# A change to a kernel

A Trainium2 kernel in raw Bass. Each change is traced through the code before it is run; then its result is given, and at the end why.

## The inputs

From the reference program:

~~~python
kernel_name = 'mk_gps_d4_gnn_r16_1f8160'
~~~

The reference program's inputs, by name, type and shape:

~~~text
x: float32 [3125, 256]
src: int32 [50000]
dst: int32 [50000]
edge_weight: float32 [50000]
L0_gnn_W: float32 [256, 256]
L0_gnn_att_src: float32 [4, 64]
L0_gnn_att_dst: float32 [4, 64]
L0_gnn_bias: float32 [256]
L0_gnn_gamma: float32 [256]
L0_gnn_beta: float32 [256]
L0_mix_w_qkv: float32 [256, 768]
L0_mix_b_qkv: float32 [768]
L0_mix_kln_g: float32 [32]
L0_mix_kln_b: float32 [32]
L0_mix_vln_g: float32 [32]
L0_mix_vln_b: float32 [32]
L0_mix_w1: float32 [256, 256]
L0_mix_b1: float32 [256]
L0_mix_w2: float32 [256, 256]
L0_mix_b2: float32 [256]
L0_ffn_gate_w: float32 [256, 8]
L0_ffn_gate_b: float32 [8]
L0_ffn_W1: float32 [8, 256, 512]
L0_ffn_b1: float32 [8, 512]
L0_ffn_W2: float32 [8, 512, 256]
L0_ffn_b2: float32 [8, 256]
L1_gnn_c1_w1: float32 [256, 256]
L1_gnn_c1_b1: float32 [256]
L1_gnn_c1_w2: float32 [256, 256]
L1_gnn_c1_b2: float32 [256]
L1_gnn_c1_g: float32 [256]
L1_gnn_c1_b: float32 [256]
L1_gnn_bn1_g: float32 [256]
L1_gnn_bn1_b: float32 [256]
L1_gnn_c2_w1: float32 [256, 256]
L1_gnn_c2_b1: float32 [256]
L1_gnn_c2_w2: float32 [256, 256]
L1_gnn_c2_b2: float32 [256]
L1_gnn_c2_g: float32 [256]
L1_gnn_c2_b: float32 [256]
L1_gnn_bn2_g: float32 [256]
L1_gnn_bn2_b: float32 [256]
L1_mix_W_qkv: float32 [256, 384]
L1_mix_W_out: float32 [128, 256]
L1_mix_b_out: float32 [256]
L1_ffn_Wg: float32 [256, 8]
L1_ffn_bg: float32 [8]
L1_ffn_bias: float32 [8]
L1_ffn_W1: float32 [8, 256, 512]
L1_ffn_b1: float32 [8, 512]
L1_ffn_W2: float32 [8, 512, 256]
L1_ffn_b2: float32 [8, 256]
L2_gnn_W: float32 [256, 256]
L2_gnn_att_src: float32 [8, 32]
L2_gnn_att_dst: float32 [8, 32]
L2_gnn_bias: float32 [256]
L2_gnn_gamma: float32 [256]
L2_gnn_beta: float32 [256]
L2_mix_W_qkv: float32 [256, 768]
L2_mix_b_qkv: float32 [768]
L2_mix_W_out: float32 [256, 256]
L2_mix_b_out: float32 [256]
L2_ffn_attention_mask: float32 [8, 1, 1, 256]
L2_ffn_wr: float32 [256, 1]
L2_ffn_br: float32 [1]
L2_ffn_w1: float32 [256, 1024]
L2_ffn_b1: float32 [1024]
L2_ffn_w2: float32 [1024, 256]
L2_ffn_b2: float32 [256]
L3_gnn_W1: float32 [256, 512]
L3_gnn_b1: float32 [512]
L3_gnn_W2: float32 [512, 512]
L3_gnn_b2: float32 [512]
L3_gnn_W3: float32 [512, 256]
L3_gnn_b3: float32 [256]
L3_mix_wq: float32 [256, 256]
L3_mix_wk: float32 [256, 256]
L3_mix_wv: float32 [256, 256]
L3_mix_wo: float32 [256, 256]
L3_mix_bo: float32 [256]
L3_mix_ln_k_g: float32 [64]
L3_mix_ln_k_b: float32 [64]
L3_mix_ln_v_g: float32 [64]
L3_mix_ln_v_b: float32 [64]
L3_ffn_Wr: float32 [256, 8]
L3_ffn_br: float32 [8]
L3_ffn_ln_g: float32 [8, 256]
L3_ffn_ln_b: float32 [8, 256]
L3_ffn_W1: float32 [8, 256, 1024]
L3_ffn_b1: float32 [8, 1024]
L3_ffn_W2: float32 [8, 1024, 256]
L3_ffn_b2: float32 [8, 256]
~~~

## The kernel

This version passes the check below. Parts that the changes do not touch are left out, as marked.

~~~python
import numpy as np
import concourse.bass as bass
from concourse import mybir
from contextlib import ExitStack
F32 = mybir.dt.float32
BF16 = mybir.dt.bfloat16
U16 = mybir.dt.uint16
I32 = mybir.dt.int32
ALU = mybir.AluOpType
ACT = mybir.ActivationFunctionType
AX = mybir.AxisListType.X
N, D, E = 3125, 256, 50000
P, T = 125, 25
# ... lines 14 to 26 left out
    def put(self, name, *key, by=1):
        v = self.value[name] = self.value.get(name, 0) + by
        assert v < 32000, name
        if key:
            self.steps[key] = (name, v)
        return self.sem(name), by
    def land(self, name, *key):
        return self.put(name, *key, by=16)
    def of(self, *key):
        name, v = self.steps.get(key, ("none", 1))
        return self.sem(name), v
    def last(self, name):
        return self.sem(name), self.value[name]
class Banks:
    def __init__(self, aps):
        self.aps, self.where = aps, {}
# ... lines 43 to 47 left out
    def take(self, *key, lo=0, hi=8):
        self.n += 1
        i = lo + self.n % (hi - lo)
        before, self.held[i], self.where[key] = self.held[i], key, i
        return self.aps[i], before
    def of(self, *key):
        return self.aps[self.where.get(key, 0)]
class Count:
# ... lines 56 to 59 left out
    memset = iota = affine_select = dma_start = indirect_dma_start = drain = wait_ge = then_inc = __call__
    def value_load(self, *a, **k):
        return 0
def bcast(v, n, k=1):
    s = list(v.shape)
    return v.unsqueeze(k).broadcast_to(s[:k] + [n] + s[k:])
def rows(v, n):
    return v.rearrange("(t p) f -> p t f", p=n)
def program(nc, inp, out):
    ctx = ExitStack()
    book = Book(lambda name: ctx.enter_context(nc.semaphore(name)))
    put, land, of, last = book.put, book.land, book.of, book.last
    arena = ctx.enter_context(nc.sbuf_tensor("arena", [128, WORDS], F32))
    banks = Banks([ctx.enter_context(nc.psum_tensor(f"bank{i}", [128, 512], F32)) for i in range(8)])
    def at(off, *dims, p=P, dt=F32):
        n = int(np.prod(dims))
        words = n if dt in (F32, I32) else (n + 1) // 2
        assert off + words <= WORDS, (off, words)
        v = arena[0:p, off:off + words]
        if dt != F32:
            v = v.bitcast(dt)
            v = v[:, 0:n]
        if len(dims) == 2:
            v = v.rearrange("p (a b) -> p a b", a=dims[0])
        elif len(dims) == 3:
            v = v.rearrange("p (a b c) -> p a b c", a=dims[0], b=dims[1])
        return v
    def dd(name, shape, dt=F32):
        return nc.dram_tensor(name, shape, dt, kind="Internal").ap()
    def vec_n(name):
        src = inp[name] if len(inp[name].shape) == 1 else inp[name].rearrange("a b -> (a b)")
# ... lines 91 to 102 left out
    X = at(X0, T, D)
    XN = at(XN0, T, D)
    XT = at(S0, 2, N, p=128)
    ident = at(K0, 128, p=128)
# ... lines 107 to 116 left out
    PV = SM + 250
    SLOTS, NT = 256, 32
    upper = at(PV, P)
# ... lines 120 to 123 left out
    MAGIC = 12582912.0
    XNT, SUM = dd("XNT", [N + 256, D]), dd("SUM", [N + 256, D])
    ROW = dd("ROW", [T, P])
    zeros, nowhere = at(PV + 367, 128, p=128), at(PV + 495, 1, p=128)
    def consts_pool(e):
        e.memset(zeros, 0.0).then_inc(*put("const"))
        e.memset(ident, 0.0).then_inc(*put("const"))
        e.memset(ones, 1.0).then_inc(*put("const"))
        e.memset(upper, 1.0).then_inc(*put("const"))
# ... lines 133 to 135 left out
        e.affine_select(out=ident, in_=ident, compare_op=ALU.not_equal, fill=1.0, base=0, pattern=[[-1, 128]],
                        channel_multiplier=1).then_inc(*put("const"))
        e.affine_select(out=tri, in_=ones[0:P, 0:P], compare_op=ALU.is_gt, fill=0.0, base=0, pattern=[[-1, P]],
                        channel_multiplier=1).then_inc(*put("const"))
        e.affine_select(out=upper, in_=upper, compare_op=ALU.is_gt, fill=0.0, base=0, pattern=[[1, P]],
                        channel_multiplier=-1).then_inc(*put("const"))
        for m, c in ((bmask32, 32), (bmask64, 64)):
            v = m.rearrange("p (b c) -> p b c", c=c)
            e.affine_select(out=v, in_=v, compare_op=ALU.is_ge, fill=0.0, base=0, pattern=[[-c, 128 // c], [0, c]],
                            channel_multiplier=1).then_inc(*put("const"))
            e.wait_ge(*last("const"))
            e.affine_select(out=v, in_=v, compare_op=ALU.is_ge, fill=0.0, base=c - 1,
                            pattern=[[c, 128 // c], [0, c]], channel_multiplier=-1).then_inc(*put("const"))
        for e8 in range(8):
            e.memset(iota8[:, e8:e8 + 1], float(8 - e8)).then_inc(*put("const"))
        e.iota(iota128.bitcast(I32), pattern=[[1, 128]], base=0, channel_multiplier=0).then_inc(*put("const"))
        e.iota(nowhere.bitcast(I32), pattern=[[1, 1]], base=N + 1, channel_multiplier=1).then_inc(*put("const"))
        e.iota(place1.bitcast(I32), pattern=[[1, 1]], base=1, channel_multiplier=1).then_inc(*put("const"))
        e.iota(kti, pattern=[[1, NT]], base=0, channel_multiplier=0).then_inc(*put("const", "consts"))
    def consts_dve(e):
        e.wait_ge(*of("consts"))
        e.tensor_copy(iota128, iota128.bitcast(I32)).then_inc(*put("const_v"))
        e.tensor_copy(nowhere, nowhere.bitcast(I32)).then_inc(*put("const_v"))
        e.tensor_copy(place1, place1.bitcast(I32)).then_inc(*put("const_v"))
# ... lines 160 to 168 stand in the diff
                *land("clear", "clear"))
        e.wait_ge(*of("clear"))
    HALVES = ((0, 13), (13, 25))
    def norm_tiles_dve(e, g, src, dst, by=None):
        for i, (t0, t1) in enumerate(HALVES):
            for t in range(t0, t1):
                if by:
                    e.wait_ge(*of(*by(t)))
                ins = e.bn_stats(st6[:, t, :], src[:, t, :])
# ... lines 178 to 189 left out
            for t in range(t0, t1):
                if t % 2 == 0:
                    e.tensor_scalar(dst[:, t, :], src[:, t, :], mv[:, t, 0:1], rs[:, t:t + 1], ALU.subtract,
                                    ALU.mult).then_inc(*put("norm_v", g, "tile", t))
    def norm_tiles_act(e, g, src, dst):
        for i, (t0, t1) in enumerate(HALVES):
# ... lines 196 to 198 left out
            for t in range(t0, t1):
                if t % 2:
                    e.activation(dst[:, t, :], src[:, t, :], ACT.Identity, bias=rs2[:, t:t + 1],
                                 scale=rs[:, t:t + 1]).then_inc(*put("norm_s", g, "tile", t))
    def turn_pe(e, g, src, ready):
# ... lines 204 to 214 left out
    def turn_dve(e, g, dst):
        for c, (n0, w) in enumerate(CH):
            e.wait_ge(*of(g, "turn", c, 0))
            e.tensor_copy(dst[:, 0, n0:n0 + w], banks.of(g, "turned", c, 0)[:, 0:w]).then_inc(
                *put("turn_v", g, "turned", c, 0))
    def turn_act(e, g, dst):
        for c, (n0, w) in enumerate(CH):
            e.wait_ge(*of(g, "turn", c, 1))
            e.activation(dst[:, 1, n0:n0 + w], banks.of(g, "turned", c, 1)[:, 0:w], ACT.Copy).then_inc(
# ... lines 224 to 232 left out
    def lin_n_pe(e, g, srcT, k, W, f, tiles, f0=0, bias=None, sem="lin_p"):
# ... lines 234 to 244 left out
    def add_x_dve(e, g, t, sem):
        e.wait_ge(*of(g, "mm", t))
        e.tensor_tensor(X[:, t, :], banks.of(g, "out", t)[0:P, 0:D], X[:, t, :], ALU.add).then_inc(
# ... lines 248 to 269 left out
    def heads_dve(e, g, heads, tmp, bias=None):
# ... lines 271 to 282 left out
        def centre(u):
# ... lines 284 to 289 left out
            e.tensor_reduce(s1, vv, AX, ALU.add).then_inc(*put("heads_v"))
# ... lines 291 to 293 left out
            e.tensor_tensor(vv, vv, bcast(s1, c, 2), ALU.subtract).then_inc(*put("heads_v", g, "centred", u))
        def spread(u):
            v, vv, tt, tv, s1, s2, s3, gg, bb = unit_of(u, heads, tmp)
            e.wait_ge(*of(g, "squared", u))
            e.tensor_reduce(s2, tv, AX, ALU.add).then_inc(*put("heads_v", g, "summed", u))
            e.wait_ge(*last("heads_v"))
            e.tensor_scalar(s2, s2, 1.0 / c, 1e-5, ALU.mult, ALU.add).then_inc(*put("heads_v", g, "spread", u))
        def scale(u):
# ... lines 302 to 305 left out
            e.tensor_tensor(vv, vv, bcast(s3, c, 2), ALU.mult).then_inc(*put("heads_v"))
            e.wait_ge(*last("heads_v"))
            e.tensor_tensor(vv, vv, bcast(gg, n), ALU.mult).then_inc(*put("heads_v"))
            e.wait_ge(*last("heads_v"))
            e.tensor_tensor(vv, vv, bcast(bb, n), ALU.add).then_inc(*put("heads_v", g, "headed", u))
# ... lines 311 to 321 left out
    def heads_act(e, g, heads, tmp, bias=False):
        def make(t0):
            for k in range(2):
                for t in range(t0, min(T, t0 + 5)):
                    if t % 2 and not bias:
                        e.wait_ge(*of(g + "kv"[k], "mm", t))
                        e.activation((kN, vN)[k][:, t, :], banks.of(g + "kv"[k], "out", t)[0:P, 0:D],
                                     ACT.Copy).then_inc(*put("heads_s", g + "kv"[k], "out", t))
# ... lines 330 to 349 left out
        for t0 in range(0, T, 5):
# ... lines 351 to 389 left out
    def queries_act(e, g, ci, bq=None):
        n0, w = CH[ci]
        for oo in range(2):
# ... lines 393 to 399 left out
            else:
                ins = e.activation(qc[ci % 2][:, oo, 0:w], banks.of(g, "q", ci, oo)[:, 0:w], ACT.Identity,
                                   bias=bq[:, oo:oo + 1])
# ... lines 403 to 409 left out
    def l0_mix_sp(e):
        for i, name in enumerate(("wq0", "wk0", "wv0")):
            e.dma_start(mixW[i], mat(inp[name])).then_inc(*land("mix_w"))
# ... lines 413 to 447 left out
    def l0_mix_act(e):
        g = "m0"
        heads_act(e, g, 8, XN, bias=True)
        for ci, (n0, w) in enumerate(CH):
            queries_act(e, g, ci, m0bq)
            for oo in range(2):
# ... lines 454 to 456 left out
                e.activation(m0hc[ci % 2][:, oo, 0:w], banks.of(g, "h", ci, oo)[:, 0:w], ACT.Gelu,
                             bias=m0b1[:, oo:oo + 1]).then_inc(*put("mix_s", g, "h", ci, oo))
# ... lines 459 to 552 left out
        ps, before = banks.take(g, "ctx")
# ... lines 554 to 658 left out
    def l2_mix_pe(e):
# ... lines 660 to 681 left out
        ps, before = banks.take(g, "norms")
# ... lines 683 to 687 left out
        for ci, (n0, w) in enumerate(CH):
# ... lines 689 to 693 left out
            for oo in range(2):
# ... lines 695 to 697 left out
                for kk in range(4):
                    lhs = (m2kv[:, kk, oo * 128:(oo + 1) * 128] if kk < 2
# ... lines 700 to 714 left out
    def l2_mix_act(e):
        g = "m2"
        def take(x, dst):
            for t in range(T):
                if t % 2:
                    e.wait_ge(*of(g + x, "mm", t))
                    if x == "v":
                        e.wait_ge(*of(g, "turn", len(CH) - 1, 1))
                    e.activation(dst[:, t, :], banks.of(g + x, "out", t)[0:P, 0:D], ACT.Copy).then_inc(
                        *put("mix_s", g + x, "out", t))
# ... lines 725 to 746 left out
        for ci, (n0, w) in enumerate(CH):
            i = ci % 2
            for oo in range(2):
# ... lines 750 to 752 left out
                e.activation(m2vc[i][:, oo, 0:w], banks.of(g, "at", ci, oo)[:, 0:w], ACT.Identity,
                             bias=m2bvt[:, oo:oo + 1]).then_inc(*put("mix_s", g, "at", ci, oo))
# ... lines 755 to 758 left out
        def take(x, dst, f):
            for t in range(T):
                if t % 2 == 0:
                    e.wait_ge(*of(g + x, "mm", t))
                    if x == "v" and t == 0:
                        e.wait_ge(*of(g, "turn", len(CH) - 1, 1))
                    e.tensor_tensor(dst[:, t, :], banks.of(g + x, "out", t)[0:P, 0:D], m2b[:, f:f + D],
                                    ALU.add).then_inc(*put("mix_v", g + x, "out", t))
# ... lines 767 to 825 left out
    def settle(e, ins, sem, *key):
        ins.then_inc(*put(sem, *key))
        e.wait_ge(*last(sem))
# ... lines 829 to 880 left out
        for t0 in range(0, T, 5):
# ... lines 882 to 901 left out
        for i, t0 in enumerate(range(0, T, 5)):
# ... lines 903 to 931 left out
        ps, before = banks.take(g, "logits")
# ... lines 933 to 941 left out
        for key, lhs in (("R", upper), ("TO", ones[0:P, 0:P])):
# ... lines 943 to 947 left out
        ps, before = banks.take(g, "rows_")
# ... lines 949 to 996 left out
    def moe_act(e, m):
# ... lines 998 to 1002 left out
        for k in range(NT):
            b1 = m.W[k % 3][:, 2 * m.hid + m.hp * D:2 * m.hid + m.hp * D + m.hp]
            for oo in range(m.hp):
# ... lines 1006 to 1008 left out
                e.activation(m.H[k % 2][:, oo, :], banks.of(g, "h", k, oo)[:, 0:SLOTS], m.fn,
                             bias=b1[:, oo:oo + 1]).then_inc(*put("moe_a", g, "h", k, oo))
    def moe_top2(e, m, V):
        src = V
        for r in range(2):
            dst, top = ((m.sel, m.m1), (m.o1, m.x1))[r]
# ... lines 1015 to 1019 left out
            if r == 0:
                settle(e, e.scalar_tensor_tensor(out=m.V2, in0=m.sel, scalar=-3e38, in1=V, op0=ALU.mult, op1=ALU.add),
                       "moe_v")
                src = m.V2
        settle(e, e.tensor_tensor(m.V2, m.sel, m.o1, ALU.add), "moe_v", m.g, "picked")
    def moe_dve(e, m):
# ... lines 1026 to 1028 left out
        ps = banks.of(g, "logits")[0:P, 0:200].rearrange("p (t e) -> p t e", e=8)
# ... lines 1030 to 1070 left out
        settle(e, e.scalar_tensor_tensor(out=m.R, in0=bcast(m.st, T), scalar=float(SLOTS), in1=m.R, op0=ALU.mult,
                                         op1=ALU.add), "moe_v")
# ... lines 1073 to 1079 left out
        settle(e, e.scalar_tensor_tensor(out=m.slo, in0=m.shi, scalar=-128.0, in1=m.sl, op0=ALU.mult, op1=ALU.add), "moe_v")
        shi, slo, wi = (v.rearrange("p i t -> p (i t)") for v in (m.shi, m.slo, m.wi))
        e.wait_ge(*of(g, "table"))
        e.tensor_tensor(m.lo1, bcast(iota128[0:P, :], 2 * T), bcast(slo, 128, 2), ALU.is_equal).then_inc(*put("moe_v"))
        e.tensor_tensor(m.hi1, bcast(iota128[0:P, 0:64], 2 * T), bcast(shi, 64, 2), ALU.is_equal).then_inc(*put("moe_v"))
# ... lines 1085 to 1095 left out
        ps = banks.of(g, "rows_")
        e.wait_ge(*of(g, "partmm", 1))
        e.tensor_scalar(m.rno, ps[:, 0:64], 1.0, None, ALU.subtract).then_inc(*put("moe_v"))
        e.wait_ge(*last("moe_v"))
        settle(e, e.scalar_tensor_tensor(out=m.rid, in0=ps[:, 64:128], scalar=float(P), in1=m.rno, op0=ALU.mult, op1=ALU.add),
               "moe_v")
# ... lines 1102 to 1107 left out
        for i in range(3):
            e.tensor_tensor(m.part1[i], m.hi1, bcast(m.wb[i].rearrange("p i t -> p (i t)"), 64, 2), ALU.mult).then_inc(
# ... lines 1110 to 1145 left out
        for i, t0 in enumerate(range(0, T, 5)):
# ... lines 1147 to 1159 left out
    def l2_ffn_sp(e):
# ... lines 1161 to 1163 left out
        vec_t(e, f2b1, inp["L2_ffn_b1"]).then_inc(*land("half_w"))
        e.dma_start(f2b2, vec_n("L2_ffn_b2")).then_inc(*land("half_w"))
        e.dma_start(f2W1, mat(inp["L2_ffn_w1"])).then_inc(*land("half_w"))
        e.dma_start(f2W2, mat(inp["L2_ffn_w2"])).then_inc(*land("half_w", "f2", "loads"))
# ... lines 1168 to 1170 left out
        e.dma_start(f2row, row_of(0, 0, N).partition_broadcast(P)).then_inc(*land("row", "f2", "row"))
    def l2_ffn_pe(e):
        g = "f2"
        ps, before = banks.take(g, "w")
# ... lines 1175 to 1182 left out
        ps, before = banks.take(g, "wT")
# ... lines 1184 to 1186 left out
        e.transpose(ps[0:T, 0:P], f2wN, ident[0:P, 0:P]).then_inc(*put("half_p", g, "wTmm"))
# ... lines 1188 to 1208 left out
    def l2_ffn_act(e):
        g = "f2"
        for ci, (n0, w) in enumerate(CH):
            for oo in range(8):
# ... lines 1213 to 1215 left out
                e.activation(f2H[ci % 2][:, oo, 0:w], banks.of(g, "h", ci, oo)[:, 0:w], ACT.Gelu_apprx_tanh,
                             bias=f2b1[:, oo:oo + 1]).then_inc(*put("half_s", g, "h", ci, oo))
    def l2_ffn_dve(e):
# ... lines 1219 to 1225 left out
        e.tensor_tensor(X, X, XN, ALU.add).then_inc(*put("half_v"))
        e.wait_ge(*of(g, "row"))
        n = 0
        for ci, (n0, w) in enumerate(CH):
            t0, t1 = n0 // P, (n0 + w) // P
            for t in range(t0, t1):
                sc, lo, hi = f2wN[:, t:t + 1], t * P, (t + 1) * P
                e.wait_ge(*last("half_v"))
                if t:
                    e.tensor_scalar(f2jk[:, 0:lo], f2row[:, 0:lo], sc, None, ALU.is_ge, ALU.add,
                                    accum_out=f2r[:, 0, t:t + 1]).then_inc(*put("half_v"))
                e.wait_ge(*last("half_v"))
                e.tensor_scalar(f2jk[:, lo:N], f2row[:, lo:N], sc, None, ALU.is_gt, ALU.add,
                                accum_out=f2r[:, 1, t:t + 1]).then_inc(*put("half_v"))
                e.wait_ge(*last("half_v"))
                e.scalar_tensor_tensor(out=f2jk[:, lo:hi], in0=f2row[:, lo:hi], scalar=sc, in1=tri, op0=ALU.is_equal,
# ... lines 1242 to 1248 left out
            for t in range(t0, t1):
                y = f2Y[n % 2]
                n += 1
                e.wait_ge(*of(g, "ymm", t))
                settle(e, e.tensor_tensor(y, banks.of(g, "y", t)[0:P, 0:D], f2b2, ALU.add), "half_v", g, "y", t)
                e.scalar_tensor_tensor(out=X[:, t, :], in0=y, scalar=f2cf[:, t:t + 1], in1=X[:, t, :], op0=ALU.mult,
                                       op1=ALU.add).then_inc(*put("half_v", g, "x", "done", t))
# ... lines 1256 to 1262 stand in the diff
    sRf, sRb = at(Q0 + 2496, 512, p=ROWS), at(Q0 + 3008, 512, p=ROWS)
    sB = [at(Q0 + 3520 + ROWS * i, ROWS, p=8) for i in range(4)]
    ncnt, nempty, ndinv = at(Q0 + 3936, T), at(Q0 + 3961, T), at(Q0 + 3986, T)
    J128 = at(Q0 + 4011, 128, p=128)
# ... lines 1267 to 1300 stand in the diff
        e.affine_select(out=J128, in_=J128, compare_op=ALU.not_equal, fill=1.0, base=-127, pattern=[[1, 128]],
                        channel_multiplier=1).then_inc(*put("prep_g", "p", "J"))
        for b in range(NB):
            if b % PB == 0:
                e.wait_ge(*of("p", "address", b // PB))
                if b == 0:
                    e.wait_ge(*of("p", "padded"))
            if b > 7:
                e.wait_ge(*of("p", "moved", b - 8))
            e.indirect_dma_start(out=REC[:, :], out_offset=bass.IndirectOffsetOnAxis(ap=ADR[:, b:b + 1], axis=0),
# ... lines 1311 to 1335 stand in the diff
            ps, before = banks.take("p", ("lrow", "trow")[i])
            if before:
                e.wait_ge(*of(*before))
            for q in range(4):
                ins = e.transpose(ps[0:100, q * 125:(q + 1) * 125], src[:, q * 100:(q + 1) * 100], ident[0:P, 0:P])
            ins.then_inc(*put("prep_p", "p", "rowmm", i))
        e.wait_ge(*of("p", "st"))
        for c in range(NB // 20):
# ... lines 1344 to 1347 left out
            for j in range(20):
                ins = e.matmul(ps[0:P, j * T:(j + 1) * T], pSL[c % 2][:, j, :], pST[:, c * 20 + j, :], start=True, stop=True)
            ins.then_inc(*put("prep_p", "p", "histmm", c))
        e.wait_ge(*of("p", "count"))
        for key, lhs in (("tot", ones[0:P, :]), ("up", upper)):
            ps, before = banks.take("p", key)
# ... lines 1354 to 1398 stand in the diff
            e.activation(pROW[i].rearrange("p q c -> p (q c)"), banks.of("p", key)[0:100, 0:500], ACT.Copy).then_inc(
                *put("prep_s", "p", key))
        for c in range(NB // 20):
            e.wait_ge(*of("p", "histmm", c))
            if c == 0:
                e.wait_ge(*of("p", "hb"))
            e.activation(pHB[:, :, 1 + c * 20:21 + c * 20], banks.of("p", "hist", c)[0:P, 0:500].rearrange(
# ... lines 1406 to 1418 stand in the diff
            settle(e, e.tensor_copy(v, v.bitcast(I32)), "prep_v")
# ... lines 1420 to 1443 stand in the diff
                e.wait_ge(*of("p", "histmm", c - 2))
            elif c == 0:
                e.wait_ge(*of("p", "padded"))
            e.tensor_tensor(pSL[c % 2], bcast(iotaL[0:P, :], 20), bcast(pL[:, c * 20:(c + 1) * 20], P, 2),
                            ALU.is_equal).then_inc(*put("prep_v", "p", "sl", c))
        e.wait_ge(*of("p", "hist", NB // 20 - 1))
        settle(e, e.tensor_reduce(ncnt, pHB[:, :, 1:NB + 1], AX, ALU.add), "prep_v", "p", "count")
        e.tensor_scalar(nempty, ncnt, 0.0, None, ALU.is_equal).then_inc(*put("prep_v"))
        e.tensor_scalar(ndinv, ncnt, 1.0, None, ALU.add).then_inc(*put("prep_v", "p", "deg"))
# ... lines 1453 to 1455 left out
        settle(e, e.tensor_scalar(pNCH, pNCH, MAGIC, None, ALU.add), "prep_v")
        settle(e, e.tensor_scalar(pNCH, pNCH, MAGIC, None, ALU.subtract), "prep_v")
        settle(e, e.tensor_tensor_scan(pCS, ones[:, 0:T], pNCH, 0.0, ALU.mult, ALU.add), "prep_v")
        e.wait_ge(*of("p", "upmm"))
        settle(e, e.tensor_copy(pUP[0:P, :], banks.of("p", "up")[0:P, 0:T]), "prep_v", "p", "up")
        settle(e, e.tensor_tensor(pTOT, pCS, pNCH, ALU.subtract), "prep_v")
        settle(e, e.scalar_tensor_tensor(out=pBASE[0:P, :], in0=pTOT[0:P, :], scalar=128.0, in1=pUP[0:P, :], op0=ALU.mult,
                                         op1=ALU.add), "prep_v")
# ... lines 1464 to 1502 stand in the diff
        settle(e, e.tensor_scalar(etid, pSLOT_K, pCS[:, 0:1], None, ALU.is_ge), "prep_v")
        for t in range(1, T - 1):
            settle(e, e.scalar_tensor_tensor(out=etid, in0=pSLOT_K, scalar=pCS[:, t:t + 1], in1=etid, op0=ALU.is_ge,
                                             op1=ALU.add), "prep_v")
        settle(e, e.tensor_scalar(eTK, etid[0:T, :], iotaP[0:T, :], None, ALU.is_equal), "prep_v", "p", "tiles")
    r0 = XN0
    rREC = at(r0, KC, 6, p=128)
    rDST, rPREV, rNEXT = (at(r0 + 2496 + 512 * i, 512, p=ROWS) for i in range(3))
    rROW = [at(r0 + 4032 + 256 * i, 512, p=ROWS, dt=BF16) for i in range(3)]
    rNEb = at(r0 + 4800, KC, p=128)
# ... lines 1513 to 1519 stand in the diff
        e.dma_start(DSTR[:, 512 * ROWS + 1:512 * ROWS + 2], rEDGE[:, 1:2]).then_inc(*land("order_e"))
        e.wait_ge(*of("o", "row", 3))
        e.dma_start(DSTR[:, 1:512 * ROWS + 1].rearrange("o (r j) -> (o r) j", j=512), rDST).then_inc(
            *land("order_e", "o", "dst"))
        e.wait_ge(*of("o", "dst"))
# ... lines 1525 to 1527 left out
        for i, dst in enumerate((SLR, STR, DLR)):
            e.wait_ge(*of("o", "row", i))
            e.dma_start(dst, rROW[i]).then_inc(*land("order_r", "o", "rows"))
        e.wait_ge(*of("o", "rows"))
        e.wait_ge(*of("o", "near"))
    def order_pe(e):
        e.wait_ge(*of("o", "rec"))
        v = rREC.rearrange("p (r g) c -> p g r c", g=4)
        for i, c in enumerate((3, 4, 1, 5)):
# ... lines 1537 to 1539 left out
            for g in range(4):
                ins = e.transpose(ps[0:ROWS, g * 128:(g + 1) * 128], v[:, g, :, c], ident[:, :])
            ins.then_inc(*put("order_p", "o", "rowmm", i))
        for i, (key, src) in enumerate((("first", rPREV), ("neb", rNEXT))):
# ... lines 1544 to 1547 left out
            for g in range(4):
                ins = e.transpose(ps[:, g * ROWS:(g + 1) * ROWS], src[:, g * 128:(g + 1) * 128], ident[0:ROWS, 0:ROWS])
            ins.then_inc(*put("order_p", "o", key + "mm"))
        ps, before = banks.take("o", "rb")
# ... lines 1552 to 1559 left out
        ps, before = banks.take("o", "ends2")
# ... lines 1561 to 1566 left out
    def order_act(e):
        for i in range(3):
            e.wait_ge(*of("o", "rowmm", i))
            e.activation(rROW[i], banks.of("o", "row", i)[0:ROWS, :], ACT.Copy).then_inc(*put("order_s", "o", "row", i))
    def order_dve(e):
# ... lines 1572 to 1574 left out
        e.tensor_copy(eidx, rREC[:, :, 0]).then_inc(*put("order_v"))
        e.tensor_copy(edl, rREC[:, :, 1]).then_inc(*put("order_v"))
        e.tensor_copy(ew, rREC[:, :, 2]).then_inc(*put("order_v"))
# ... lines 1578 to 1585 left out
        for key, dst in (("first", efirst), ("neb", rNEb)):
# ... lines 1587 to 1591 left out
        for i, src in enumerate((sRf, sRb)):
            e.tensor_copy(rB[2 * i], src[:, 0:1].broadcast_to([ROWS, 8])).then_inc(*put("order_v"))
# ... lines 1594 to 1614 left out
    def pass_begin_dve(e, m):
        e.memset(m.acc, 0.0).then_inc(*put("pass_v"))
        e.tensor_scalar(etidi, etid, float(m.full), None, ALU.mult).then_inc(*put("pass_v"))
# ... lines 1618 to 1626 left out
    def pass_pe(e, m):
        for k in range(KC):
# ... lines 1629 to 1631 left out
            e.wait_ge(*of(m.g, "onehot", k))
# ... lines 1633 to 1635 left out
            else:
                e.wait_ge(*of(m.g, "rows", k))
            e.matmul(ps[0:P, 0:m.full], m.S[k % SRING], m.G[k % RING], start=True, stop=True).then_inc(
                *put("pass_p", m.g, "summed", k))
    def pass_act(e, m):
        for k in range(KC):
            if k >= RING:
                e.wait_ge(*of(m.g, "summed", k - RING))
            e.activation(m.G[k % RING][:, m.width:m.full], m.extra[:, k, :], ACT.Copy).then_inc(
                *put("pass_s", m.g, "extra", k))
    def pass_dve(e, m):
        offs = []
        def onehot(k):
            if k < KC:
# ... lines 1650 to 1656 left out
                ins.then_inc(*put("pass_v", m.g, "onehot", k))
        def weigh(k):
            c = m.width // m.heads
            v = m.G[k % RING][:, 0:m.width].rearrange("p (h c) -> p h c", c=c)
            e.wait_ge(*of(m.g, "rows", k))
            e.tensor_tensor(v, v, bcast(m.factor[:, k, :], c, 2), ALU.mult).then_inc(*put("pass_v", m.g, "weighed", k))
# ... lines 1663 to 1718 left out
    def source_sp(e, a):
        e.dma_start(a.W, mat(inp[a.pre + "_W"])).then_inc(*land("gat_w"))
# ... lines 1721 to 1723 left out
        for t0 in range(0, T, 5):
            e.wait_ge(*of(a.g, "out", t0 + 4))
            e.wait_ge(*of(a.g, "out", t0 + 3))
            e.dma_start(rows(a.table, P)[:, t0:t0 + 5, :], a.h1[:, t0:t0 + 5].rearrange("p t h c -> p t (h c)")).then_inc(
# ... lines 1728 to 1732 left out
    def source_act(e, a):
        for t in range(T):
            if t % 2:
                e.wait_ge(*of(a.g, "mm", t))
                e.activation(a.h1[:, t, :, 0:a.C], banks.of(a.g, "out", t)[0:P, 0:D].rearrange("p (h c) -> p h c", c=a.C),
                             ACT.Copy).then_inc(*put("gat_s", a.g, "out", t))
# ... lines 1739 to 1750 left out
        for att, dst in zip(a.att, (a.asN, a.adN)):
# ... lines 1752 to 1757 left out
        settle(e, e.scalar_tensor_tensor(out=a.slN, in0=a.slN, scalar=0.2, in1=a.slN, op0=ALU.mult, op1=ALU.max), "gat_v")
    def logits_sp(e, a):
        for i in range(KC // 16):
            for j, src in enumerate((SLR, DLR, STR)):
                if i > 1:
                    e.wait_ge(*of(a.g, "looked", i - 2))
                e.dma_start(a.pieces[i % 2][j], src.rearrange("r j -> (r j)")[i * 2048:(i + 1) * 2048].partition_broadcast(
                    (P, P, T)[j])).then_inc(*land("logit_p%d" % (i % 2), a.g, "piece", i))
    def logits_pe(e, a):
# ... lines 1767 to 1769 left out
        for q in range(6 * H // 6):
# ... lines 1771 to 1774 left out
            for u in range(6):
                j, s = (6 * q + u) // 3, u % 3
                src = (a.hi, a.mid, a.lo)[s][1 + j // H][:, j % H, :]
# ... lines 1778 to 1825 left out
        for i, src in enumerate((a.asN, a.adN, a.slN)):
# ... lines 1827 to 1868 left out
        settle(e, e.scalar_tensor_tensor(out=a.as_, in0=a.as_, scalar=0.2, in1=a.as_, op0=ALU.mult, op1=ALU.max), "logit_v")
# ... lines 1870 to 1931 left out
    def largest_dve(e, a):
# ... lines 1933 to 1940 left out
        for i in range(2):
# ... lines 1942 to 1957 left out
            src = banks.of(a.g, "in", 2 if i else 0)[0:ROWS, 0:H]
# ... lines 1959 to 1994 left out
        settle(e, e.scalar_tensor_tensor(out=den, in0=v[:, :, :, C], scalar=a.eps, in1=exs, op0=ALU.add, op1=ALU.add),
               "join_v")
# ... lines 1997 to 2013 left out
        for t0 in range(0, T, 5):
# ... lines 2015 to 2038 left out
        for t0 in range(0, T, 5):
# ... lines 2040 to 2057 left out
    def conv_pe(e, g, src, wa, wb, bias, ready=None):
# ... lines 2059 to 2061 left out
        lin_n_pe(e, g, src, 2, wa, D, range(T), bias=bias[0:1, :], sem="conv_p")
# ... lines 2063 to 2098 left out
    def conv_act(e, g, bb):
# ... lines 2100 to 2103 left out
        for ci, (n0, w) in enumerate(CH):
# ... lines 2105 to 2109 left out
            for oo in range(2):
                e.wait_ge(*of(g, "secondmm", ci, oo))
                e.activation(c1h2[:, oo, n0:n0 + w], banks.of(g, "second", ci, oo)[:, 0:w], ACT.Identity,
                             bias=bb[:, oo:oo + 1]).then_inc(*put("conv_s", g, "second", ci, oo))
# ... lines 2114 to 2245 left out
    def l3_gnn_act(e):
        for ci, (n0, w) in enumerate(CH):
# ... lines 2248 to 2252 left out
            for oo in range(4):
                e.wait_ge(*of("d3a", "tmm", ci, oo))
                e.activation(d3hT[:, oo, n0:n0 + w], banks.of("d3a", "t", ci, oo)[:, 0:w], ACT.Tanh,
                             bias=d3b1[:, oo:oo + 1]).then_inc(*put("deg_s", "d3a", "t", ci, oo))
        scaled_act(e, "d3c", d3acc2, 512)
        for ci, (n0, w) in enumerate(CH):
            for kk in range(4):
                e.wait_ge(*of("d3c", "turn", ci, kk))
                e.activation(d3hT[:, kk, n0:n0 + w], banks.of("d3c", "h", ci, kk)[:, 0:w], ACT.Tanh,
                             bias=d3b2[:, kk:kk + 1]).then_inc(*put("deg_s", "d3c", "h", ci, kk))
        scaled_act(e, "d3e", d3acc, D)
    def l3_gnn_dve(e):
# ... lines 2265 to 2292 left out
        for t0 in range(0, T, 5):
            e.tensor_tensor(X[:, t0:t0 + 5, :], X[:, t0:t0 + 5, :], bcast(d3b3, 5), ALU.add).then_inc(*put("deg_v"))
# ... lines 2295 to 2482 left out
    def gpsimd_program(e):
# ... lines 2484 to 2503 left out
        r = rest(e, r + 1)
        r = rest(e, r + 1)
        r = rest(e, r + 1)
        r = rest(e, r + 1)
        l3_gnn_pool(e)
# ... lines 2509 to 2515 stand in the diff
        fence(e, 1)
        l0_mix_sp(e)
        fence(e, 2)
        fence(e, 3)
        source_sp(e, gats[0])
# ... lines 2521 to 2552 left out
        for t0 in range(0, T, 5):
            e.wait_ge(*of("f3", "x", "done", t0 + 4))
            e.dma_start(rows(out, P)[:, t0:t0 + 5, :], X[:, t0:t0 + 5, :]).then_inc(*land("out"))
        e.wait_ge(*last("out"))
    count = Count()
    for step in (tensor_program, scalar_program, vector_program, gpsimd_program, sync_program):
# ... lines 2559 to 2595 left out
        elif name in _DERIVED:
# ... lines 2597 to 2608 left out
def kernel(**inputs):
# ... lines 2610 to 2613 left out
    aps = {n: nc.dram_tensor(n, a.shape, mybir.dt.from_np(a.dtype), kind="ExternalInput").ap()
# ... lines 2615 to 2619 left out
~~~

## The check

Each version is built for the chip and then run in the instruction-level simulator with its race detector on. The run must end, and the outputs must be finite and agree with the reference within bounds. A version can fail by a data race, a semaphore race, a deadlock, NaN or inf, wrong values, a read of memory that it has not written, or a refusal by the build. The simulator fills memory that was never written with NaN and refuses most reads of bytes that still belong to an earlier tile.

## Change 1, to the kernel above

~~~diff
--- before.py
+++ after.py
@@ -160,9 +160,6 @@
         e.tensor_copy(kj, kti).then_inc(*put("const_v"))
         e.wait_ge(*last("const_v"))
         e.tensor_scalar(kslots, kj[:, 0:T], float(SLOTS), None, ALU.mult).then_inc(*put("const_v"))
-    def consts_sp(e):
-        e.dma_start(X, rows(inp["x"], P)).then_inc(*land("x", "x"))
-        e.wait_ge(*of("x"))
     def clear_sp(e):
         for v in (XNT, SUM):
             e.dma_start(v[N:N + 256, :].rearrange("(a b) (c d) -> a (b c) d", b=2, d=128), bcast(zeros, 4)).then_inc(
@@ -1256,7 +1253,6 @@
     KC = 416
     NB, PB = 400, 40
     ROWS = KC // 4
-    HUGE = 3221225472.0
     eidx, edl, ew = at(Q0, KC, p=128, dt=I32), at(Q0 + 416, KC, p=128), at(Q0 + 832, KC, p=128)
     etid, etidi = at(Q0 + 1248, KC, p=128), at(Q0 + 1664, KC, p=128, dt=I32)
     efirst = at(Q0 + 2080, KC, p=128)
@@ -1267,34 +1263,34 @@
     eTK = at(Q0 + 4139, KC, p=T, dt=BF16)
     iotaL, iotaP = at(Q0 + 4347, P, p=128), at(Q0 + 4472, 1, p=128)
     J104 = J128[0:ROWS, 128 - ROWS:128]
-    VAL = at(42000, NB, 6)
-    ADR = at(44400, NB, dt=I32)
+    VAL = at(42000, NB, 6, p=128)
+    ADR = at(44400, NB, p=128, dt=I32)
     p0 = XN0
     pSI, pDI = at(p0, NB, dt=I32), at(p0 + 400, NB, dt=I32)
     pT, pL, pW = at(p0 + 800, NB), at(p0 + 1200, NB), at(p0 + 1600, NB)
-    pONE = at(p0 + 2000, 1, dt=BF16)
-    pSLOT, pC1, pC2 = (at(p0 + 2400 + 400 * i, NB) for i in range(3))
-    pSLOT_K = at(p0 + 2800, KC, p=128)
+    pSLOT, pC1 = at(p0 + 2500, NB), at(p0 + 2900, NB)
+    pSLOT_K = at(p0 + 2500, KC, p=128)
     pCS, pNCH, pTOT, pUP, pBASE = (at(p0 + 3600 + 32 * i, T, p=128) for i in range(5))
-    pJK = [at(41300 + 250 * i, 4, 125, dt=BF16) for i in range(2)]
-    pNT, pIDB = at(p0 + 3928, 125, dt=BF16), at(p0 + 3992, 126, dt=BF16)
+    pONE = at(p0 + 3928, 1, dt=BF16)
     pROW = [at(p0 + 4056 + 250 * i, 4, 125, p=100, dt=BF16) for i in range(2)]
-    pTMP = at(p0 + 4600, 5, NB)
-    pSEL = at(p0 + 4600, 20, T)
+    pSEL = [at(p0 + 4600 + 1000 * i, 20, 2 * T) for i in range(2)]
     pST = at(p0 + 6600, NB, T, dt=BF16)
-    pHI, pLO = at(p0 + 11600, NB, T, dt=BF16), at(p0 + 16600, NB, T, dt=BF16)
+    pX = [at(p0 + 11600 + 3500 * i, PB, 2 * T + P, dt=BF16) for i in range(2)]
+    pLR = at(p0 + 18600, PB, P, dt=BF16)
     pHB = at(p0 + 21600, T, NB + 1)
     pSL = [at(p0 + 31640 + 1250 * i, 20, P, dt=BF16) for i in range(2)]
-    pLR = [at(p0 + 21600 + 5000 * i, PB, P, dt=BF16) for i in range(2)]
-    pTR = [at(p0 + 24100 + 5000 * i, PB, P, p=T, dt=BF16) for i in range(2)]
+    pTR = [at(p0 + 31640 - 31640 * i, PB, P, p=T, dt=BF16) for i in range(2)]
     pPAD = at(p0 + 31640, KC, 6, p=128)
-    REC = dd("REC", [128 * KC, 6])
+    pJK = [at(41300 + 125 * i, 2, P, dt=BF16) for i in range(4)]
+    SPARE = 128 - P
+    REC = dd("REC", [128 * KC + SPARE * NB, 6])
     LROW, TROW = dd("LROW", [NB, P], BF16), dd("TROW", [NB, P], BF16)
     SLR, STR, DLR = (dd(n, [ROWS, 512], BF16) for n in ("SLR", "STR", "DLR"))
     DSTR = dd("DSTR", [1, 512 * ROWS + 2])
     def prep_pool(e):
         e.iota(iotaL.bitcast(I32), pattern=[[1, P]], base=0, channel_multiplier=0).then_inc(*put("prep_g"))
         e.iota(iotaP.bitcast(I32), pattern=[[1, 1]], base=0, channel_multiplier=1).then_inc(*put("prep_g"))
+        e.iota(ADR, pattern=[[SPARE, NB]], base=128 * KC - P, channel_multiplier=1).then_inc(*put("prep_g"))
         e.iota(etidi, pattern=[[1, KC]], base=0, channel_multiplier=0).then_inc(*put("prep_g", "p", "iotas"))
         e.memset(J128, 0.0).then_inc(*put("prep_g"))
         e.wait_ge(*last("prep_g"))
@@ -1311,25 +1307,30 @@
                                  in_=VAL[:, b, :], in_offset=None).then_inc(*land("sort%d" % (b % 8), "p", "moved", b))
         for i in range(8):
             e.wait_ge(*of("p", "moved", NB - 1 - i))
-    def prep_sp(e):
-        e.dma_start(pDI, inp["dst"].rearrange("(p b) -> p b", b=NB)).then_inc(*land("edges"))
+    def edges_sp(e):
+        e.dma_start(pDI, inp["dst"].rearrange("(p b) -> p b", b=NB)).then_inc(*land("edges", "p", "targets"))
         e.dma_start(pSI, inp["src"].rearrange("(p b) -> p b", b=NB)).then_inc(*land("edges"))
         e.dma_start(pW, inp["edge_weight"].rearrange("(p b) -> p b", b=NB)).then_inc(
             *land("edges", "p", "edges"))
+        e.dma_start(X, rows(inp["x"], P)).then_inc(*land("x", "x"))
+    def prep_sp(e):
         e.wait_ge(*of("p", "pad"))
-        e.dma_start(REC.rearrange("(p k) c -> p (k c)", p=128), pPAD.rearrange("p k c -> p (k c)")).then_inc(
+        e.dma_start(REC[0:128 * KC, :].rearrange("(p k) c -> p (k c)", p=128), pPAD.rearrange("p k c -> p (k c)")).then_inc(
             *land("prep_pad", "p", "padded"))
         for i, (dst, key) in enumerate(((LROW, "lrow"), (TROW, "trow"))):
             e.wait_ge(*of("p", key))
             e.dma_start(dst.rearrange("(q r) c -> r q c", r=100), pROW[i]).then_inc(*land("prep_rows", "p", "rows"))
         e.wait_ge(*of("p", "rows"))
-        e.wait_ge(*of("p", "split"))
+        e.wait_ge(*of("p", "count"))
         for i in range(NB // PB):
+            if i:
+                e.wait_ge(*of("p", "onehot", i - 1))
             if i > 1:
-                e.wait_ge(*of("p", "pairsmm", 10 * i - 11))
-            e.dma_start(pLR[i % 2], LROW[i * PB:(i + 1) * PB, :].partition_broadcast(P)).then_inc(*land("prep_b%d" % (i % 2)))
+                e.wait_ge(*of("p", "pairsmm", 20 * i - 21))
+            e.dma_start(pLR, LROW[i * PB:(i + 1) * PB, :].partition_broadcast(P)).then_inc(*land("prep_b"))
             e.dma_start(pTR[i % 2], TROW[i * PB:(i + 1) * PB, :].partition_broadcast(T)).then_inc(
-                *land("prep_b%d" % (i % 2), "p", "piece", i))
+                *land("prep_b", "p", "piece", i))
+        e.wait_ge(*of("x"))
     def prep_pe(e):
         e.wait_ge(*of("p", "tl"))
         for i, src in enumerate((pL, pT)):
@@ -1354,45 +1355,32 @@
             if before:
                 e.wait_ge(*of(*before))
             e.matmul(ps[0:lhs.shape[1], 0:T], lhs, ncnt, start=True, stop=True).then_inc(*put("prep_p", "p", key + "mm"))
-        e.wait_ge(*of("p", "split"))
         def ranks(n):
-            i, r = n // 10, n % 10
+            i, r = n // 20, n % 20
+            if r == 0 and i > 1:
+                e.wait_ge(*of("p", "rank", i - 2))
+            e.wait_ge(*of("p", "pairs", n))
+            for j in range(2):
+                ins = e.matmul(banks.aps[6 + i % 2][0:P, r * 2 + j:r * 2 + j + 1], pJK[n % 4][:, j, :], pONE, start=True,
+                               stop=True)
+            ins.then_inc(*put("prep_p", "p", "rankmm", n))
+        for n in range(NB // 2):
+            i, r = n // 20, n % 20
             if r == 0:
-                ps, before = banks.take("p", "rank", i, lo=6, hi=8)
-                if before:
-                    e.wait_ge(*of(*before))
-            ps = banks.of("p", "rank", i)
-            e.wait_ge(*of("p", "pairs", n))
-            for j in range(4):
-                ins = e.matmul(ps[0:P, r * 4 + j:r * 4 + j + 1], pJK[n % 2][:, j, :], pONE, start=True, stop=True)
-            ins.then_inc(*put("prep_p", "p", "rankmm", n))
-        for n in range(NB // 4):
-            i, c, q = n // 10, n % 10 // 5, n % 5
-            if n % 10 == 0:
-                e.wait_ge(*of("p", "onehot", i))
-            if q == 0:
-                ps, before = banks.take("p", "sel", 2 * i + c, hi=6)
-                if before:
-                    e.wait_ge(*of(*before))
-                for j in range(20):
-                    b = i * PB + c * 20 + j
-                    lhs = pLR[i % 2][:, c * 20 + j, :]
-                    e.matmul(ps[0:P, j * T:(j + 1) * T], lhs, pHI[:, b, :], start=True, stop=False)
-                    ins = e.matmul(ps[0:P, j * T:(j + 1) * T], lhs, pLO[:, b, :], start=False, stop=True)
-                ins.then_inc(*put("prep_p", "p", "selmm", 2 * i + c))
-            ps, before = banks.take("p", "pairs", n, hi=6)
-            if before:
-                e.wait_ge(*of(*before))
-            for j in range(4):
-                o = c * 20 + q * 4 + j
-                out_ = ps[0:P, j * 125:(j + 1) * 125]
-                e.matmul(out_, pLR[i % 2][:, o, :], pLR[i % 2][:, o, :], start=True, stop=False)
-                e.matmul(out_, pTR[i % 2][:, o, :], pTR[i % 2][:, o, :], start=False, stop=False)
-                ins = e.matmul(out_, pIDB[:, 0:P], pNT, start=False, stop=True)
+                e.wait_ge(*of("p", "lo", i))
+            if n > 5:
+                e.wait_ge(*of("p", "pairs", n - 6))
+                e.wait_ge(*of("p", "picked", n - 6))
+            for j in range(2):
+                x, o = pX[i % 2][:, 2 * r + j, :], 175 * j
+                e.matmul(banks.aps[n % 6][0:P, o:o + 175], x[:, 2 * T:], x, start=True, stop=False)
+                ins = e.matmul(banks.aps[n % 6][0:P, o + 50:o + 175], pTR[i % 2][:, 2 * r + j, :], pTR[i % 2][:, 2 * r + j, :],
+                               start=False, stop=True)
             ins.then_inc(*put("prep_p", "p", "pairsmm", n))
-            if n:
-                ranks(n - 1)
-        ranks(NB // 4 - 1)
+            if n > 1:
+                ranks(n - 2)
+        ranks(NB // 2 - 2)
+        ranks(NB // 2 - 1)
     def prep_act(e):
         for i, key in enumerate(("lrow", "trow")):
             e.wait_ge(*of("p", "rowmm", i))
@@ -1406,13 +1394,24 @@
                 "p (j t) -> p t j", t=T), ACT.Copy).then_inc(*put("prep_s", "p", "hist", c))
         e.wait_ge(*of("p", "deg"))
         e.activation(ndinv, ndinv, ACT.Sqrt).then_inc(*put("prep_s", "p", "root"))
-        e.wait_ge(*of("p", "minus"))
-        for n in range(NB // 4):
+        def high(i):
+            if i < NB // PB:
+                if i > 1:
+                    e.wait_ge(*of("p", "pairsmm", 20 * i - 21))
+                e.activation(pX[i % 2][:, :, 0:T].rearrange("p b t -> p t b"), pHB[:, :, i * PB:(i + 1) * PB], ACT.Copy
+                             ).then_inc(*put("prep_s", "p", "hi", i))
+        e.wait_ge(*of("p", "bases"))
+        high(0)
+        for n in range(NB // 2):
+            i, r = n // 20, n % 20
+            if r == 2:
+                high(i + 1)
             e.wait_ge(*of("p", "pairsmm", n))
-            if n > 1:
-                e.wait_ge(*of("p", "rankmm", n - 2))
-            e.activation(pJK[n % 2].rearrange("p j c -> p (j c)"), banks.of("p", "pairs", n)[0:P, 0:500], ACT.Relu,
-                         bias=pC2[:, 0:1]).then_inc(*put("prep_s", "p", "pairs", n))
+            if n > 19 and r % 10 == 0:
+                e.wait_ge(*of("p", "chosen", n // 10 - 2))
+            e.activation(pSEL[n // 10 % 2][:, 2 * (n % 10):2 * (n % 10) + 2, :],
+                         banks.aps[n % 6][0:P, 0:350].rearrange("p (j c) -> p j c", c=175)[:, :, 0:2 * T], ACT.Copy
+                         ).then_inc(*put("prep_s", "p", "picked", n))
     def prep_dve(e):
         for v in (iotaL, iotaP):
             e.wait_ge(*of("p", "iotas"))
@@ -1420,24 +1419,23 @@
         e.tensor_copy(etid, etidi).then_inc(*put("prep_v"))
         e.memset(pHB[:, :, 0], 0.0).then_inc(*put("prep_v", "p", "hb"))
         e.memset(pPAD, 0.0).then_inc(*put("prep_v"))
-        e.tensor_copy(pIDB[:, 0:P], ident[0:P, 0:P]).then_inc(*put("prep_v"))
+        e.memset(VAL, 0.0).then_inc(*put("prep_v"))
         e.memset(pONE, 1.0).then_inc(*put("prep_v"))
-        e.tensor_scalar(pNT, upper, 1.0, None, ALU.subtract).then_inc(*put("prep_v"))
         e.wait_ge(*last("prep_v"))
         e.memset(pPAD[:, :, 1], -1.0).then_inc(*put("prep_v"))
         e.memset(pPAD[:, :, 5], -1.0).then_inc(*put("prep_v", "p", "pad"))
         e.wait_ge(*of("p", "edges"))
-        e.tensor_copy(VAL[:, :, 5], pDI).then_inc(*put("prep_v"))
-        e.tensor_copy(VAL[:, :, 2], pW).then_inc(*put("prep_v"))
-        settle(e, e.tensor_copy(VAL[:, :, 0], pSI), "prep_v")
-        for val, t, l in ((VAL[:, :, 5], pT, pL), (VAL[:, :, 0], VAL[:, :, 4], VAL[:, :, 3])):
-            settle(e, e.tensor_scalar(t, val, 125.0, None, ALU.is_ge), "prep_v")
-            for j in range(2, T):
-                settle(e, e.scalar_tensor_tensor(out=t, in0=val, scalar=125.0 * j, in1=t, op0=ALU.is_ge, op1=ALU.add),
-                       "prep_v")
+        for c, src in ((5, pDI), (2, pW), (0, pSI)):
+            ins = e.tensor_copy(VAL[0:P, :, c], src)
+            ins.then_inc(*put("prep_v"))
+        e.wait_ge(*last("prep_v"))
+        for val, t, l in ((VAL[0:P, :, 5], pT, pL), (VAL[0:P, :, 0], VAL[0:P, :, 4], VAL[0:P, :, 3])):
+            settle(e, e.tensor_scalar(t, val, 0.008, -0.496, ALU.mult, ALU.add), "prep_v")
+            settle(e, e.tensor_scalar(t, t, MAGIC, None, ALU.add), "prep_v")
+            settle(e, e.tensor_scalar(t, t, MAGIC, None, ALU.subtract), "prep_v")
             settle(e, e.scalar_tensor_tensor(out=l, in0=t, scalar=-125.0, in1=val, op0=ALU.mult, op1=ALU.add), "prep_v",
                    "p", "tl" if t is pT else "sltl")
-        e.tensor_copy(VAL[:, :, 1], pL).then_inc(*put("prep_v"))
+        e.tensor_copy(VAL[0:P, :, 1], pL).then_inc(*put("prep_v"))
         e.tensor_tensor(pST, bcast(iotaL[0:P, 0:T], NB), bcast(pT, T, 2), ALU.is_equal).then_inc(*put("prep_v", "p", "st"))
         for c in range(NB // 20):
             if c > 1:
@@ -1464,39 +1462,53 @@
         for t in range(T):
             ins = e.tensor_tensor_scan(pHB[:, t, 0:NB], ones[0:P, 0:1].broadcast_to([P, NB]), pHB[:, t, 0:NB],
                                        pBASE[0:P, t:t + 1], ALU.mult, ALU.add)
-        settle(e, ins, "prep_v")
-        for t0 in range(0, T, 5):
-            q = pHB[:, t0:t0 + 5, 0:NB]
-            hi, lo = (v[:, :, t0:t0 + 5].rearrange("p b t -> p t b") for v in (pHI, pLO))
-            settle(e, e.tensor_scalar(pTMP, q, HUGE, None, ALU.add), "prep_v")
-            settle(e, e.tensor_scalar(hi, pTMP, HUGE, None, ALU.subtract), "prep_v")
-            settle(e, e.tensor_tensor(lo, q, hi, ALU.subtract), "prep_v", "p", "split")
-        e.memset(pC2[:, 0:1], -1.0).then_inc(*put("prep_v", "p", "minus"))
-        def onehots(i):
+        settle(e, ins, "prep_v", "p", "bases")
+        def onehots(i, step):
             if i < NB // PB:
-                e.wait_ge(*of("p", "piece", i))
-                e.tensor_scalar(pLR[i % 2], pLR[i % 2], iotaP[0:P, :], None, ALU.is_equal).then_inc(*put("prep_v"))
-                e.tensor_scalar(pTR[i % 2], pTR[i % 2], iotaP[0:T, :], None, ALU.is_equal).then_inc(
-                    *put("prep_v", "p", "onehot", i))
-        onehots(0)
-        for i in range(NB // PB):
-            onehots(i + 1)
-            for c in range(2):
-                b0 = i * PB + c * 20
-                e.wait_ge(*of("p", "selmm", 2 * i + c))
-                settle(e, e.tensor_tensor(pSEL, banks.of("p", "sel", 2 * i + c)[0:P, 0:500].rearrange("p (j t) -> p j t", t=T),
-                                          pST[:, b0:b0 + 20, :], ALU.mult), "prep_v", "p", "sel", 2 * i + c)
-                settle(e, e.tensor_reduce(pSLOT[:, b0:b0 + 20], pSEL, AX, ALU.add), "prep_v")
-            bs = slice(i * PB, (i + 1) * PB)
-            s, c1 = pSLOT[:, bs], pC1[:, bs]
-            e.wait_ge(*of("p", "rankmm", 10 * i + 9))
-            settle(e, e.tensor_tensor(s, s, banks.of("p", "rank", i)[0:P, 0:PB], ALU.add), "prep_v", "p", "rank", i)
-            settle(e, e.tensor_scalar(c1, s, 1.0 / 128, -127.0 / 256, ALU.mult, ALU.add), "prep_v")
-            settle(e, e.tensor_scalar(c1, c1, MAGIC, None, ALU.add), "prep_v")
-            settle(e, e.tensor_scalar(c1, c1, MAGIC, None, ALU.subtract), "prep_v")
-            settle(e, e.scalar_tensor_tensor(out=s, in0=c1, scalar=-128.0, in1=s, op0=ALU.mult, op1=ALU.add), "prep_v")
-            settle(e, e.scalar_tensor_tensor(out=s, in0=s, scalar=float(KC), in1=c1, op0=ALU.mult, op1=ALU.add), "prep_v")
-            settle(e, e.tensor_copy(ADR[:, bs], s), "prep_v", "p", "address", i)
+                x = pX[i % 2]
+                if step == 0:
+                    e.wait_ge(*of("p", "piece", i))
+                    if i > 1:
+                        e.wait_ge(*of("p", "pairsmm", 20 * i - 21))
+                    e.tensor_scalar(x[:, :, 2 * T:], pLR, iotaP[0:P, :], None, ALU.is_equal).then_inc(
+                        *put("prep_v", "p", "onehot", i))
+                elif step == 1:
+                    e.tensor_scalar(pTR[i % 2], pTR[i % 2], iotaP[0:T, :], None, ALU.is_equal).then_inc(*put("prep_v"))
+                else:
+                    e.wait_ge(*of("p", "hi", i))
+                    e.tensor_tensor(x[:, :, T:2 * T].rearrange("p b t -> p t b"), pHB[:, :, i * PB:(i + 1) * PB],
+                                    x[:, :, 0:T].rearrange("p b t -> p t b"), ALU.subtract).then_inc(
+                        *put("prep_v", "p", "lo", i))
+        for step in range(3):
+            onehots(0, step)
+        for n in range(NB // 2):
+            i, r = n // 20, n % 20
+            if r in (4, 7, 12):
+                onehots(i + 1, (4, 7, 12).index(r))
+            e.wait_ge(*of("p", "pairsmm", n))
+            if n > 3:
+                e.wait_ge(*of("p", "rankmm", n - 4))
+            e.scalar_tensor_tensor(out=pJK[n % 4], in0=banks.aps[n % 6][0:P, 0:350].rearrange("p (j c) -> p j c", c=175)[
+                :, :, 2 * T:], scalar=2.0, in1=bcast(upper, 2), op0=ALU.is_ge, op1=ALU.mult).then_inc(
+                *put("prep_v", "p", "pairs", n))
+            if r % 10 == 9:
+                c = n // 10
+                sel = pSEL[c % 2].rearrange("p b (s t) -> p b s t", t=T)
+                e.wait_ge(*of("p", "picked", n))
+                settle(e, e.tensor_tensor(sel, sel, bcast(pST[:, c * 20:(c + 1) * 20, :], 2, 2), ALU.mult), "prep_v")
+                settle(e, e.tensor_reduce(pSLOT[:, c * 20:(c + 1) * 20], pSEL[c % 2], AX, ALU.add), "prep_v",
+                       "p", "chosen", c)
+            if r == 19:
+                bs = slice(i * PB, (i + 1) * PB)
+                s, c1 = pSLOT[:, bs], pC1[:, bs]
+                e.wait_ge(*of("p", "rankmm", n))
+                settle(e, e.tensor_tensor(s, s, banks.aps[6 + i % 2][0:P, 0:PB], ALU.add), "prep_v", "p", "rank", i)
+                settle(e, e.tensor_scalar(c1, s, 1.0 / 128, -127.0 / 256, ALU.mult, ALU.add), "prep_v")
+                settle(e, e.tensor_scalar(c1, c1, MAGIC, None, ALU.add), "prep_v")
+                settle(e, e.tensor_scalar(c1, c1, MAGIC, None, ALU.subtract), "prep_v")
+                settle(e, e.scalar_tensor_tensor(out=s, in0=c1, scalar=-128.0, in1=s, op0=ALU.mult, op1=ALU.add), "prep_v")
+                settle(e, e.scalar_tensor_tensor(out=s, in0=s, scalar=float(KC), in1=c1, op0=ALU.mult, op1=ALU.add), "prep_v")
+                settle(e, e.tensor_copy(ADR[0:P, bs], s), "prep_v", "p", "address", i)
         e.wait_ge(*of("p", "root"))
         e.reciprocal(ndinv, ndinv).then_inc(*put("prep_v"))
         settle(e, e.tensor_copy(pSLOT_K, etid), "prep_v")
@@ -1513,7 +1525,7 @@
     rB = [at(r0 + 5216 + 8 * i, 8, p=ROWS) for i in range(4)]
     rEDGE = at(r0 + 5256, 2, p=1)
     def order_sp(e):
-        e.dma_start(rREC.rearrange("p k c -> p (k c)"), REC.rearrange("(p k) c -> p (k c)", p=128)).then_inc(
+        e.dma_start(rREC.rearrange("p k c -> p (k c)"), REC[0:128 * KC, :].rearrange("(p k) c -> p (k c)", p=128)).then_inc(
             *land("order", "o", "rec"))
         e.wait_ge(*of("o", "edge"))
         e.dma_start(DSTR[:, 0:1], rEDGE[:, 0:1]).then_inc(*land("order_e"))
@@ -2509,7 +2521,7 @@
         r = rest(e, r + 1)
         moe_pool(e, moes[2])
     def sync_program(e):
-        consts_sp(e)
+        edges_sp(e)
         r = rest(e, 1)
         prep_sp(e)
         clear_sp(e)
~~~

### Trace

1. The diff in order.
 - `consts_sp` is removed. Its load of X moves to `edges_sp`, and the wait on "x" moves to the end of `prep_sp`.
 - HUGE, pHI, pLO, pTMP, pC2, pNT and pIDB go.
 - VAL and ADR grow to 128 partitions. pX, a single pLR, four pJK and two pSEL are laid out anew, and REC gains 1200 rows.
 - A third iota fills ADR.
 - The semaphores prep_b0 and prep_b1 become one "prep_b".
 - PE: pairs now go two per bank into `banks.aps[n % 6]`, and ranks into banks 6 and 7, without `take`.
 - ACT: `high` and "picked". DVE: the compare, `onehots` in three steps, "chosen", and a new tile formula.
 - `order_sp` reads a slice of REC.

2. Layout in words from p0.
 - pTR[1] holds 40*125 bf16 = 2500 words, 0..2500, over pSI, pDI, pT, pL and pW. pSLOT is 2500..2900 and pC1 2900..3300.
 - pONE is at 3928, pROW 4056..4556, pSEL 4600..6600, pST 6600..11600.
 - pX holds 40*175 bf16 = 3500 words each, 11600..18600. pLR is 18600..21100.
 - pHB is 25*401 = 10025 words, 21600..31625. pSL, pPAD and pTR[0] share 31640..34140.
 - pJK is 41300..41800, VAL 42000..44400, ADR 44400..44800.
 The top of the printed extent does not grow.

3. Can a DMA into pTR destroy live inputs? The DMA for i=0 follows `e.wait_ge(*of("p", "count"))`. The count follows every hist copy, hence every read of pSL, and pSL itself waited for "padded". The DMA into pTR[1] follows "onehot" 0, which DVE issues after its last reads of pL and pT, and the copies of pSI, pDI and pW. PE read pL and pT for "lrow" and "trow", and prep_sp waited for their copies. The aliases close.

4. One semaphore for all pieces: can piece i+1 fill the count of piece i? Piece i waits for 32(i+1). Piece i+1 is issued after "onehot" i, which DVE posts after its own wait for piece i. The Trainium skill's DMA page warns of two in-flight DMAs filling each other's count. Here the next pair starts only after the full count, and the two DMAs of one pair are waited for together. The same wait frees pLR. For pTR, `20 * i - 21` at i=2 is 19, the last pair of group 0, and at i=9 it is 159, the last of group 7. Both are right.

5. X and the edges. The edge loads reach 48 on "edges", and "p","edges" waits for all 48. X uses its own semaphore. `e.wait_ge(*of("x"))` stands before `fence(e, 1)` and `l0_mix_sp`. The printed prep code does not read X. The fence body is left out, but the SP passes its wait before it.

6. Spare records. ADR = 53248-125+3b+p, so p=125..127 gives 53248+3b+0..2. The maximum is 54447, and REC has 54448 rows. Rows are unique within each DMA. Partitions 0..124 are overwritten per block before "address". The iota precedes "iotas" on the same counter, which DVE waits for. VAL is zeroed over 128 partitions before the column copies, with a wait between. The padding DMA and `order_sp` use rows 0..53247 only, so unwritten spare rows are not read.

7. Tile formula. For val=125t+l it gives t+0.008l-0.496, within 0.496 of t. The margin 0.004 far exceeds fp32 error at 25. MAGIC is added and subtracted in separate settled instructions. The result is exact.

8. Pair arithmetic. The first matmul uses `x[:, 2 * T:]` as lhs and all 175 columns as rhs: columns 0..24 give the high base, 25..49 the low, 50..174 equal positions. The second adds equal tiles at 50..174 with `start=False`. Those bits were set by the first. For j=1, `start=True` clears bits of the bank after j=0 has ended, and data stays. Columns 0..49 are not in the output of the matmul with `stop`; the skill's PSUM page says last_mm has no observable effect on hardware, which does not settle it for the simulator. 350 fp32 fit the 512 of a bank. Equality of both gives 2, and `is_ge` 2 times upper keeps k<m. The sum over k is the rank.

9. Precision. pHB is below 65536. Its bf16 rounding leaves an integer of at most 128 (255 if truncated), exact in bf16. One-hot products are exact in the fp32 accumulation. pSEL viewed [P,20,2,25] times pST broadcast at axis 2 fits, and the reduction over 50 adds high and low.

10. First use of banks without `take`. Pair 0 waits for "lo" 0, which follows "bases", hence the count, all hist copies and the upmm copy. pNCH's derivation from the totals is in lines left out, but pBASE is computed from it on DVE. Banks 0..7 are therefore drained as far as the printed lines show. A later `take` does not see these uses in `held`. The next phase comes only after `fence(e, 1)`.

11. Loop, n=0, 1, 2. PE does pairs 0, 1, then pairs 2 and ranks(0), which waits for DVE's "pairs" 0. DVE at n waits for pairsmm n and rankmm n-4; rankmm n-4 comes right after pairsmm n-2. At n=6 PE waits for "pairs" 0 and "picked" 0, both readers of bank 0. pJK[n % 4] is guarded by rankmm n-4.

12. Group change, n=19. DVE waits for rankmm 19, which PE issues after pairs 21. Pair 20 needs "lo" 1, issued by DVE at n=12. "hi" 1 is issued by ACT at n=2. Pair 21 needs only pairs and picks of 15. No cycle. At n=20 ACT needs "chosen" 0, issued by DVE at n=9. DVE at n=9 needs "picked" 9, which needs no later step. At n=199 `ranks` 198 and 199 follow the loop, so the last wait is met.

13. pX reuse. high(2) at n=22 waits for pairsmm 19, onehots(2,0) the same; step 2 waits for "hi" and writes columns 25..49. ACT, DVE step 0 and DVE step 2 write disjoint columns. PE's "lo" wait covers all. Rank banks: ranks of group 2 wait for "rank" 0, DVE's read of bank 6.

14. After pairsmm n, ACT reads columns 0..49 and DVE columns 50..174 of the same bank, with no order between them. Does this count? The skill's PSUM page says ScalarE-read with VectorE-read on one bank and quadrant collides on the chip. No bytes are written in either access, so it is no data race in the usual sense. Whether the check flags two reads of one bank is not shown. The suspicion stays open as the main risk.

15. Operand legality: the compare has one PSUM input, its other is upper in SBUF, with bf16 output in SBUF. GpSimd's one new instruction is the iota into ADR. ACT's copies go PSUM to SBUF or SBUF to SBUF. Nothing is refused by a stated rule.

16. Weighing: values, counts, aliases and waits all close. The riskiest access is the shared read of `banks.aps[n % 6]`, where PE's rewrite is closed by the two waits on "pairs" and "picked" n-6; the read against read remains a possible bank conflict. The forecast is a pass, with B as the next likeliest.

Verdict before the run: it passes the check (chance of passing: 75 in 100).

### Result

The version failed with a data race.

~~~text
PsumBankConflict: PSUM bank conflict (core 0): Activation READ(bank0) and the earlier DVE READ(bank0) both use PSUM bank 0, partitions 0-31, and nothing orders them: the earlier instruction is DVE instruction #86 and engine Activation is only synchronized with DVE instructions through #85.
Prior Instruction I-33979 : DVE TensorScalarPtr wait:S[prep_p]>=25 out=[dt.bfloat16@arena_set+82600:[[102400, 125], [1, 250]]] in=[dt.float32@bank0_set+50:[[512, 125], [175, 2], [1, 125]], 2, dt.float32@arena_set+50595:[[51200, 125], [0, 2], [1, 125]]] op0=AluOpType.is_ge reverse0=False op1=AluOpType.mult reverse1=False apply_transpose=False is_tensor_scalar_addr=False is_scalar_tensor_tensor=True is_tensor_tensor_scan=False negate_second_output=False  update:S[prep_v]++1
Current Instruction I-29074 : ACT Activation wait:S[prep_p]>=25 out=[dt.float32@arena_set+11000:[[51200, 125], [1, 100]]] in=[dt.float32@bank0_set:[[512, 125], [175, 2], [1, 50]], 0, 1, 0] func=ActivationFunctionType.Copy  update:S[prep_s]++1
~~~

## Trying a fix

Step 14 names this fault. At n=0, Activation's "picked" read and DVE's compare (#86) both wait only for `prep_p>=25`, pairsmm 0, and read bank0 at columns 0 and 50. Activation knows DVE through #85. ACT needs "pairs" n; DVE waits for "picked" n only after it has posted "pairs" n, so this direction closes no cycle.

~~~diff
--- before.py
+++ after.py
@@ -1408,4 +1408,5 @@
                 high(i + 1)
             e.wait_ge(*of("p", "pairsmm", n))
+            e.wait_ge(*of("p", "pairs", n))
             if n > 19 and r % 10 == 0:
                 e.wait_ge(*of("p", "chosen", n // 10 - 2))
~~~

ACT now reads each pair bank only after DVE's compare of that pair has completed, and PE's rewrite six pairs later still waits for both. DVE posts "pairs" n before it waits for "picked" n at r % 10 == 9, and "hi" i+1 needs only pairs before r == 2, so no cycle forms. No count or space changes. A second fault in the untested tail, such as values or a later bank, remains the risk; a pass is likely. Chance of passing: 83 in 100.

The patched version passed the check.

The run confirms the cause and the patch: the added wait orders ACT's read after DVE's compare and cures the conflict. It gives up the overlap of the two reads. The kept "pairsmm" wait is now implied. The forecast's "needs only pairs before r == 2" omits "chosen" 2i-2, for which ACT waits at n=20i when i is at least 1; that closes no cycle either. The patched version was not run on a chip.

## Why change 1 failed

The rule that decides the case is in the message and on the PSUM page of the Trainium skill: accesses of two engines to one PSUM bank in the same quadrant of 32 partitions must be ordered, reads against reads included.

Before the change "pairs" and "sel" took turns in banks 0 to 5, and each use of a bank had one reader: ACT's Relu for "pairs", DVE for "sel". PE waited for that reader, through `before`, ahead of the next use. The change put both results into one bank and gave it two readers.

The hazard exists on a chip too. The page reports ScalarE-read with VectorE-read on one bank and quadrant raising PSUM_COLLISION, disjoint columns included, with mostly wrong data for the colliding readers. This kernel on a chip: not run.

The trace in hindsight. Step 14 named the exact pair and the exact rule, then failed to follow it: "No bytes are written in either access, so it is no data race in the usual sense." The PSUM page counts reads against reads, so the suspicion should have closed as a fault. Step 16's "values, counts, aliases and waits all close" contradicts that open step.

Step 11 saw both readers of bank 0, but treated them only as guards for PE's rewrite.

Step 10's "Banks 0..7 are therefore drained" rests partly on lines left out, as that step itself says. Step 2 lists pJK, VAL and ADR under "words from p0", but 41300, 42000 and 44400 are offsets from the start of the arena. Neither point changes the result.

To carry over. When a change lets two of TensorE, ScalarE and VectorE access one PSUM bank in the same quadrant of 32 partitions, check that waits order the two accesses, even when both only read. A shared wait on the matmul does not order two reads that follow it, and disjoint columns do not help; different banks or different quadrants do.
